# A change to a kernel

A Trainium2 kernel in raw Bass. Each change is traced through the code before it is run; then its result is given, and at the end why.

## The inputs

From the reference program:

~~~python
kernel_name = 'mk_perceiver_d1_seqx_r4_7f30c4'
~~~

The reference program's inputs, by name, type and shape:

~~~text
x: float32 [16, 64, 256]
ctx_1024: float32 [16, 1024, 256]
L0_xattn_cos: float32 [1024, 32]
L0_xattn_sin: float32 [1024, 32]
L0_xattn_ln_lat_g: float32 [256]
L0_xattn_ln_lat_b: float32 [256]
L0_xattn_ln_ctx_g: float32 [256]
L0_xattn_ln_ctx_b: float32 [256]
L0_xattn_Wq: float32 [256, 1024]
L0_xattn_Wkv: float32 [256, 2048]
L0_xattn_Wo: float32 [1024, 256]
L0_xattn_bo: float32 [256]
L0_attn_Wqkv: float32 [768, 256]
L0_attn_bqkv: float32 [768]
L0_attn_Wout: float32 [256, 256]
L0_attn_bout: float32 [256]
L0_attn_proj: float32 [16, 16, 64]
L0_ffn_Wg: float32 [256, 8]
L0_ffn_W1: float32 [8, 256, 1024]
L0_ffn_b1: float32 [8, 1024]
L0_ffn_W2: float32 [8, 1024, 256]
L0_ffn_b2: float32 [8, 256]
~~~

## The kernel

This version passes the check below. Parts that the changes do not touch are left out, as marked.

~~~python
from contextlib import ExitStack
import numpy as np
import concourse.bass as bass
from concourse import mybir
F32 = mybir.dt.float32
F32R = mybir.dt.float32r
U32 = mybir.dt.uint32
I32 = mybir.dt.int32
ALU = mybir.AluOpType
ACT = mybir.ActivationFunctionType
P = 128
B, N, D = 16, 64, 256
S = 1024
H, DH = 16, 64
HALF = DH // 2
INNER = H * DH
KC = D // P
PAIRS = H // 2
ST = S // P
TOK = B * N
TT = TOK // P
STEPS = B * PAIRS
QUADS = STEPS // 4
HT = ST // 2
HALF_S = S // 2
# ... lines 26 to 40 left out
AH, AD, AM = 16, 16, 64
# ... lines 42 to 44 left out
def build(nc, x, ctx_1024, cos, sin, lat_g, lat_b, ctx_g, ctx_b, Wq, Wkv, Wo, bo, Wqkv, bqkv, Wout, bout, proj,
          Wg, W1, b1, W2, b2, out):
    with ExitStack() as ctx:
# ... lines 48 to 64 left out
        with ExitStack() as turning:
            xt = sb("xt", [P, D // HALF, HT, HALF], F32, turning)
# ... lines 67 to 79 left out
        before = sb("before", [P, TT + 1, E])
# ... lines 81 to 84 left out
        wk_hi = sb("wk_hi", [P, KC, INNER], F32R, xattn)
        wk_lo = sb("wk_lo", [P, KC, INNER], F32R, xattn)
# ... lines 87 to 92 left out
        xc = sb("xc", [P, 3, 2, HT, D], F32R, xattn)
# ... lines 94 to 117 left out
        p_hi = sb("p_hi", [P, 2, 2, HT, D], F32R, xattn)
        with ExitStack() as rounding:
            pr = sb("pr", [P, 2, 2, HT, D], F32, rounding)
        p_lo = sb("p_lo", [P, 2, 2, HT, D], F32R, xattn)
        xl = raw[:, 1]
        qo = sb("qo", [P, PAIRS, TOK], F32, xattn)
# ... lines 124 to 180 left out
        wo = sb("wo", [P, PAIRS, D], F32, lin)
# ... lines 182 to 198 left out
        bank = ctx.enter_context(nc.psum_tensor("bank", [P, 8, 512], F32))
        flat = bank[:].rearrange("p a b -> p (a b)")
        psK, psS = flat[:, 0:1024], flat[:, 1024:2048]
        psZ, psT = (bank[:, 6], bank[:, 7]), bank[:, 5]
# ... lines 203 to 238 left out
        q_ps, q_act = sem("q_ps"), sem("q_act")
# ... lines 240 to 245 left out
        z_ps, zt_done, o_ps, o_half, o_sum, o_done = (
            sem(n) for n in ("z_ps", "zt_done", "o_ps", "o_half", "o_sum", "o_done"))
        part_hi_done, part_lo_done, h_split = sem("part_hi_done"), sem("part_lo_done"), sem("h_split")
        y_ps, y_done, bo_ld, x2_ld, xbo_done = (sem(n) for n in ("y_ps", "y_done", "bo_ld", "x2_ld", "xbo_done"))
        def wait(eng, s, count):
            if count > 0:
                eng.wait_ge(s, count)
        def there(j):
            return 0 <= j < STEPS
        def due(j, first):
            return j >= first and (j - first) % 4 == 0 and (j - first) // 4 < QUADS
        def expert_of(eng, g):
            return eng.value_load(group_expert[0:1, g:g + 1], min_val=0, max_val=E - 1)
        def tile_at(n):
            return n // HT % 3, n % HT
        def tile_cols(whole, t):
            return whole.rearrange("p k (i t s) -> p k i t s", t=HT, s=HALF)[:, :, :, t]
        def by_tile(whole):
            return whole.rearrange("p (t i s) -> p t i s", t=HT, s=HALF)
# ... lines 265 to 277 left out
        def half_of(j):
            return 2 * (j // PAIRS) + j % 4 // 2
        def pairs_of(j):
            return [j % PAIRS // 4 * 4 + j % 2 * 2 + a for a in range(2)]
        def last_key(h):
            return h // 2 * PAIRS + 5 + h % 2 * 2
# ... lines 284 to 297 left out
        def wq_high(n):
            return wq_part(p_hi, n)
        def wq_low(n):
            return wq_part(p_lo, n)
        def lat_parts(part):
            return xc[:, 2, part].rearrange("p t d -> p (t d)").rearrange("p (k n) -> p k n", k=KC)
        def lat_part(part, u):
            return lat_parts(part)[:, :, u * P:(u + 1) * P]
# ... lines 306 to 311 left out
        def _(sp):
            def context(b, i):
                tiles = slice(2 * i, 2 * i + 2)
# ... lines 315 to 317 left out
            for i in range(2):
                half = slice(i * TT // 2, (i + 1) * TT // 2)
# ... lines 320 to 336 left out
            def step(j):
                h = half_written(j)
                if h:
                    sp.wait_ge(xt_done, HT * (h - 1))
                    wait(sp, xt_moved, 80 * (h - 2))
# ... lines 342 to 344 left out
                if due(j, 6):
                    n = (j - 6) // 4
                    sp.wait_ge(zt_done, 2 * n + 2)
                    wait(sp, lsum_ld, 64 * n)
                    sp.dma_start(l_parts[:], zt[P - 1:P, KC - 1].rearrange("o (p e) -> o p e", e=4)).then_inc(lsum_ld, 16)
                if there(j + 4):
                    i = j % 2
                    sp.wait_ge(kw_done, 2 * (j + 5))
                    wait(sp, kr_done, j + 3)
# ... lines 354 to 356 left out
                if due(j, 7):
# ... lines 358 to 365 left out
                if due(j, 8):
                    n = (j - 8) // 4
                    sp.wait_ge(lsum_ld, 64 * n + 32)
                    wait(sp, o_done, n)
# ... lines 370 to 376 left out
            for j in range(STEPS + 5):
# ... lines 378 to 384 left out
                if j in (STEPS - 14, STEPS - 12):
                    i = (j - STEPS + 14) // 2
                    half = slice(i * TT // 2, (i + 1) * TT // 2)
                    sp.wait_ge(x_lo_done, TILES - 2 * ST + (i + 1) * HT)
                    sp.wait_ge(xt_done, TILES - 3 * ST + (i + 1) * HT)
# ... lines 390 to 395 left out
                if j in (STEPS - 5, STEPS - 4):
                    half = slice((j - STEPS + 5) * PAIRS // 2, (j - STEPS + 6) * PAIRS // 2)
                    sp.wait_ge(z_ps, STEPS - PAIRS)
# ... lines 399 to 454 left out
        def _(pool):
# ... lines 456 to 466 left out
            for c in range(2):
                t = slice(c * TT // 2, (c + 1) * TT // 2)
# ... lines 469 to 481 left out
            def keys_summed(j):
                if there(j + 2):
                    i = j % 2
                    pool.wait_ge(ku_done, 2 * (j + 3))
                    wait(pool, p_lo_done, j)
# ... lines 487 to 497 left out
            def rows_low(j):
                if there(j + 4):
                    n, t = tile_at(j + 4)
                    pool.wait_ge(x_hi_done, j + 5)
                    pool.tensor_tensor(xc[:, n, 1, t, 0:D - 1], raw[:, (j + 4) // ST % 2, (j + 4) % ST, 0:D - 1], xc[:, n, 0, t, 0:D - 1].bitcast(F32),
# ... lines 503 to 512 left out
            for c in range(2):
                t = slice(c * ST // 2, (c + 1) * ST // 2)
# ... lines 515 to 524 left out
            deviations(-2)
            rows_low(-2)
            keys_summed(-1)
            deviations(-1)
            rows_low(-1)
            for j in range(STEPS):
                keys_summed(j)
                deviations(j)
                rows_low(j)
                if j == STEPS - 2:
                    pool.wait_ge(s_ps, STEPS - 3)
                    pool.memset(vbd[:], 0.0).then_inc(vbd_ones, 1)
                    pool.wait_ge(vbd_ones, 1)
                    for b in range(2):
                        at = b * (AD + 1) + AD
                        pool.memset(vbd[b * N:(b + 1) * N, :, :, at:at + 1], 1.0).then_inc(vbd_ones, 1)
                        pool.wait_ge(vbd_ones, b + 2)
            def moment_scale(c, t):
                pool.wait_ge(l_stats[c], t + 1)
                pool.tensor_tensor(vpe[:, c, t:t + 1], mom[:, c, t, 1:2], cvec[:, 1:2], ALU.add).then_inc(l_var[c], 1)
                pool.wait_ge(l_var[c], t + 1)
                pool.tensor_tensor(rsd[:, c, t:t + 1], vpe[:, c, t:t + 1], cvec[:, 0:1], ALU.pow).then_inc(l_rstd[c], 1)
            def output_bias(t):
                if t == 0:
                    pool.wait_ge(bo_ld, 32)
                pool.wait_ge(xn_done[0], t + 1)
                pool.tensor_tensor(raw[:, 0, t], raw[:, 0, t], bout_all[:], ALU.add).then_inc(x1b_done, 1)
            def scatter(t):
                if t == 0:
                    pool.wait_ge(fill_st, 16 * (QUADS + 1))
                pool.wait_ge(slot_done, t + 1)
                if t == EARLY_TILES:
                    for g in range(EARLY):
                        pool.wait_ge(xs_ld[g], 16)
                pool.wait_ge(second_done, t + 1)
                for k in range(TOPK):
                    pool.indirect_dma_start(x_slots, bass.IndirectOffsetOnAxis(ap=slot[:, k, t:t + 1], axis=0), xn_all[:, k, t], None).then_inc(scattered, 16)
            moment_scale(0, 0)
            output_bias(0)
            moment_scale(0, 1)
            for s in range(TT + 1):
                if 2 <= s <= TT - 2:
                    moment_scale(0, s + 1)
                if 0 <= s - 1:
                    moment_scale(1, s - 1)
                if 0 <= s - 2:
                    scatter(s - 2)
                if s == 0:
                    moment_scale(0, 2)
                if s + 1 < TT:
                    output_bias(s + 1)
            def add_rows(g):
                pool.wait_ge(ys_done, g + 1)
                if g >= 1:
                    pool.wait_ge(ys_st, 16 * g)
                pool.indirect_dma_start(acc, bass.IndirectOffsetOnAxis(ap=result_no[:, g % 2:g % 2 + 1], axis=0), ys[:, g % 2], None,
                                        bounds_check=TOK - 1, oob_is_err=False, compute_op=ALU.add).then_inc(ys_st, 16)
            pool.wait_ge(acc_st, 16 * TT)
            add_rows(0)
            scatter(TT - 1)
            for g in range(1, GROUPS):
                add_rows(g)
        @block.scalar
        def _(act):
            act.wait_ge(fill_done, 2)
            for f, tab in enumerate((ctab, stab)):
                act.wait_ge(tab_ps, f + 1)
                act.copy(tab[:], (psK, psS)[f]).then_inc(tab_done, 1)
            act.wait_ge(tab_ps, 3)
            act.copy(vecs[:].rearrange("p v k -> p (v k)"), psZ[0][:, 0:4 * KC]).then_inc(vec_done, 1)
            def lat_turned(t):
                act.wait_ge(latT_ps, t + 1)
                for k in range(1 if t < TT // 2 else KC):
                    last = act.activation(latT[:, k, t * P:(t + 1) * P], lat_bank(t, k), ACT.Identity,
                                          bias=vecs[:, 1, k:k + 1], scale=vecs[:, 0, k:k + 1])
                last.then_inc(latT_done, 1)
            def key_weights(k):
                act.wait_ge(wk_ld, 16)
                act.copy(wk_hi[:, k], wk_raw[:, k]).then_inc(wk_hi_done, 1)
            def biases():
# ... lines 605 to 611 stand in the diff
                if c == KC - 1:
                    wait(act, lsum_ld, 64 * n - 48)
                act.copy(zt[:, c], psZ[c]).then_inc(zt_done, 1)
            def normalised(j):
                for n in stats_at(j - 1):
                    i = n % 2
                    x_ = raw[:, n // ST % 2, n % ST]
                    act.wait_ge(shift_done, n + 1 - ST)
                    if n == ST:
                        act.wait_ge(xhat_done, ST)
                    act.activation(x_, x_, ACT.Identity, bias=shift[:, i:i + 1], scale=rstd[:, i:i + 1]).then_inc(xhat_done, 1)
            def rows_high(j):
                if there(j + 4):
                    n, t = tile_at(j + 4)
                    act.wait_ge(xhat_done, j + 5)
                    if t == 0 and j + 4 >= 3 * HT:
                        h = (j + 4) // HT - 3
                        act.wait_ge(z_ps, h // 2 * PAIRS + h % 2 * 2 + 6)
                    act.copy(xc[:, n, 0, t, 0:D - 1], raw[:, (j + 4) // ST % 2, (j + 4) % ST, 0:D - 1]).then_inc(x_hi_done, 1)
            def context_high(t):
                n, at = tile_at(t)
                low = tile_cols(low_as_read(n), at)
                act.wait_ge(xT_ps, t + 1)
                for k in range(KC):
                    last = act.activation(low[:, k], psT[:, k * P:(k + 1) * P].rearrange("p (i s) -> p i s", s=HALF), ACT.Identity,
                                          bias=vecs[:, 3, k:k + 1], scale=vecs[:, 2, k:k + 1])
                last.then_inc(ctf_done, 1)
                act.wait_ge(ctf_done, t + 1)
                act.copy(tile_cols(ct[:, n, 0], at), low).then_inc(ct_hi_done, 1)
            def half_high(h):
                low = low_as_read(h)
                act.wait_ge(xt_moved, 80 * (h - 1))
                for k in range(KC):
                    last = act.activation(low[:, k], low[:, k], ACT.Identity, bias=vecs[:, 3, k:k + 1], scale=vecs[:, 2, k:k + 1])
                last.then_inc(ctf_done, 1)
                act.wait_ge(ctf_done, ST + h - 1)
                act.copy(ct[:, h % 3, 0], low).then_inc(ct_hi_done, HT)
            def exponential(j):
                act.wait_ge(s_ps, j + 1)
                wait(act, z_ps, j // 2 * 2 - 2)
                act.activation(step_part(pr, j).rearrange("p (t h c) -> p h t c", h=2, c=P), heads[j % 2].rearrange("p h (t c) -> p h t c", c=P),
                               ACT.Exp, scale=SCALE).then_inc(exp_done, 1)
            def weights_high(j):
# ... lines 655 to 662 stand in the diff
                    wait(act, o_done, n)
                    act.copy(o_part[:], out_bank(n)).then_inc(o_half, 1)
                if j == STEPS - 2:
                    weights_turned(3)
                    weights_turned(4)
# ... lines 668 to 673 stand in the diff
                if half_written(j - 1):
                    half_high(half_written(j - 1))
                loads(j)
                if j == STEPS - 4:
                    act.wait_ge(tab_ps, 4)
                    act.copy(vecs2[:], bank[:, 1, 0:E * FT + 4]).then_inc(vec_done, 1)
                    weights_turned(0)
                if j == STEPS - 2:
                    weights_turned(5)
                    weights_turned(6)
# ... lines 684 to 691 stand in the diff
                if j == STEPS - 3:
                    weights_turned(1)
                    weights_turned(2)
                if j == STEPS - 1:
                    weights_turned(7)
            def loads(j):
                if j >= -1 and j % 2 == 1 and (j + 1) // PAIRS + 2 < B:
                    b, i = (j + 1) // PAIRS + 2, (j + 1) % PAIRS // 2
                    if j + 1 < ST:
                        act.wait_ge(xT_ps, j + 3)
                    else:
                        act.wait_ge(xt_done, j + 3 - ST)
                    act.wait_ge(x_lo_done, j + 3)
                    tiles = slice(2 * i, 2 * i + 2)
                    act.dma_start(raw[:, b % 2, tiles], ctx_1024[b].rearrange("(p t) d -> p t d", t=ST)[:, tiles]).then_inc(ctx_ld[i], 16)
                if there(j) and j % 4 == 0:
                    act.dma_start(x_slots[j * N:(j + 4) * N, :].rearrange("(r p) d -> p r d", p=P), fill[:].unsqueeze(1).to_broadcast([P, 2, D + 2])).then_inc(fill_st, 16)
                if j == 1:
                    act.dma_start(x_slots[E * TOK:, :], fill[:]).then_inc(fill_st, 16)
                if j in (STEPS - 10, STEPS - 9):
                    r = j - STEPS + 10
                    act.wait_ge(xt_moved, 80 * (2 * B - 3) + 64)
                    for h in range(2):
                        act.dma_start(wout_raw[:, r, h * P:(h + 1) * P].rearrange("p (g d) -> p g d", d=AD),
                                      Wout[r * P:(r + 1) * P, :].rearrange("p (g h d) -> p h g d", h=2, d=AD)[:, h]).then_inc(wout_ld, 16)
                if j == STEPS - 8:
                    act.dma_start(bo_all[:], bo.partition_broadcast(P)).then_inc(bo_ld, 16)
                    act.dma_start(bout_all[:], bout.partition_broadcast(P)).then_inc(bo_ld, 16)
            def weights_turned(n):
                act.wait_ge(lw_ps, n + 1)
                w, c = (woutT, n) if n < 2 else (wqkvT, n - 2)
                act.copy(w[:, :, c * P:(c + 1) * P], bank[:, n % 2, 0:D].rearrange("p (k c) -> p k c", k=KC)).then_inc(lw_done, 1)
            def queries(g, c):
                act.wait_ge(q_ps, PAIRS * c + g + 1)
                act.copy(qo[:, g, c * 512:(c + 1) * 512], q_bank(g, c)).then_inc(q_act, 1)
            def latents_high(u):
                act.wait_ge(latT_done, TT // 2 + u + 1)
                act.copy(lat_part(0, u), latT[:, :, (TT // 2 + u) * P:(TT // 2 + u + 1) * P]).then_inc(part_hi_done, 1)
            def latents_normalised(t):
                act.wait_ge(xl_nmr_done, 2 * (t // (TT // 2)) + 2)
                act.activation(xl[:, t], xl[:, t], ACT.Identity, bias=xl_nmr[:, t:t + 1], scale=xl_rsd[:, t:t + 1]).then_inc(xl_norm_act, 1)
            latents_normalised(2)
            latents_normalised(3)
            act.wait_ge(vec_done, 1)
            for t in range(TT // 2):
                lat_turned(t)
            act.copy(bcol[:], vecs[:, 3].unsqueeze(2).to_broadcast([P, KC, HALF])).then_inc(vec_done, 1)
            for t in range(TT // 2, TT):
                latents_normalised(t)
            act.wait_ge(wq_ld, 16)
            for n in range(PAIRS // 2):
                act.copy(wq_high(n), wq_raw[:, :, n * 2 * P:(n + 1) * 2 * P]).then_inc(part_hi_done, 1)
            key_weights(0)
            key_weights(1)
            for g in range(7):
                queries(g, 0)
                if g < TT // 2:
                    lat_turned(TT // 2 + g)
                if g == 5:
                    biases()
                if g >= 3:
                    latents_high(g - 3)
                if g >= 1:
                    context_high(g - 1)
            rows_high(-4)
            context_high(6)
            act.wait_ge(w_last_ld, 32)
            act.activation(w_last[:], w_last[:], ACT.Identity, scale=g_last[:]).then_inc(bias_done, 1)
            queries(7, 0)
            context_high(7)
            normalised(-4)
            queries(0, 1)
            rows_high(-3)
            queries(1, 1)
            normalised(-3)
            rows_high(-2)
            queries(2, 1)
            normalised(-2)
            rows_high(-1)
            queries(3, 1)
# ... lines 772 to 870 left out
        def _(dve):
            for c, v in ((2, -0.5), (3, EPS)):
                dve.memset(consts[:, c:c + 1], v)
            for part in range(2):
                last = dve.memset(xc[:, 0:2, part, :, D - 1:D].bitcast(F32), 1.0 - part)
# ... lines 876 to 895 left out
            def key_weights(k):
                dve.wait_ge(wk_ld, 16)
                dve.wait_ge(wk_hi_done, k + 1)
                dve.tensor_tensor(wk_lo[:, k], wk_raw[:, k], wk_hi[:, k].bitcast(F32), ALU.subtract).then_inc(wk_lo_done, 1)
            def value_weights(k):
                rows = slice(0, P if k == 0 else P - 1)
# ... lines 902 to 918 left out
            def blocks_turned(j):
                for n in stats_at(j - 2):
                    dve.wait_ge(xhat_done, n + 1)
                    if n % HT == 0:
                        wait(dve, xt_moved, 80 * (n // HT - 3) + 64)
                    dve.transpose(xt[:, :, n % HT], raw[:, n // ST % 2, n % ST].rearrange("p (k s) -> p k s", s=HALF)).then_inc(xt_done, 1)
            def clamped(j):
                if there(j):
# ... lines 927 to 937 left out
            def weights_low(j):
                if there(j):
                    dve.wait_ge(p_hi_done, j + 1)
                    dve.tensor_tensor(step_part(p_lo, j), step_part(pr, j), step_part(p_hi, j).bitcast(F32), ALU.subtract).then_inc(p_lo_done, 1)
            def keys_turned(j, a):
                if there(j + 4):
                    i, f = j % 2, j % 4 // 2
                    cols, places = slice(a * 512, (a + 1) * 512), slice(f * HALF_S, (f + 1) * HALF_S)
                    dve.wait_ge(k_ps, 2 * (j + 4) + a + 1)
                    if a == 0:
                        if j >= -2:
                            dve.wait_ge(sw_ld[i], 64 * ((j + 2) // 2 + 1))
                        wait(dve, s_ps, j + 1)
                    keys_ = psK[:, cols].rearrange("p (i t s) -> p t i s", t=HT, s=HALF)
                    dve.tensor_tensor(by_tile(kw[:, i, cols]), keys_, by_tile(stab[:, places]), ALU.mult).then_inc(kw_done, 1)
                    dve.tensor_tensor(by_tile(kr_at(j)[:, cols]), keys_, by_tile(ctab[:, places]), ALU.mult).then_inc(ku_done, 1)
# ... lines 954 to 957 left out
            def half_low(h):
                dve.wait_ge(ct_hi_done, HT * (h + 1))
                dve.tensor_tensor(ct[:, h % 3, 1], low_as_read(h), ct[:, h % 3, 0].bitcast(F32), ALU.subtract).then_inc(ct_lo_done, HT)
            def two_steps(j):
# ... lines 962 to 968 left out
                if due(j, 10):
# ... lines 970 to 972 left out
                if due(j + 1, 7):
# ... lines 974 to 981 left out
            for t in range(ST):
                if t % 2 == 0:
                    dve.wait_ge(ctx_ld[t // 2], 16)
                if t % HT == 0:
                    dve.wait_ge(xl_nmr_done, 2 * (t // HT) + 2)
# ... lines 987 to 992 left out
            def latents_low(u):
                dve.wait_ge(part_hi_done, PAIRS // 2 + u + 1)
                dve.tensor_tensor(lat_part(1, u), latT[:, :, (TT // 2 + u) * P:(TT // 2 + u + 1) * P], lat_part(0, u).bitcast(F32),
                                  ALU.subtract).then_inc(part_lo_done, 1)
            for n in range(ST):
                dve.wait_ge(rstd_done, (n // HT + 1) * ST)
# ... lines 999 to 1055 left out
            def values(t):
# ... lines 1057 to 1060 left out
                for b in range(2):
                    rows, at = slice(b * N, (b + 1) * N), b * (AD + 1)
# ... lines 1063 to 1139 left out
            for j in range(0, STEPS, 2):
                two_steps(j)
                if j == 2:
                    dve.wait_ge(q_ps, 2 * PAIRS)
                    for part in range(2):
                        last = dve.memset(xc[:, 2, part, :, D - 1:D].bitcast(F32), 1.0 - part)
# ... lines 1146 to 1275 left out
            def split(g, c):
# ... lines 1277 to 1282 left out
                half = slice(c * FT // 2 * ROWS, (c + 1) * FT // 2 * ROWS)
# ... lines 1284 to 1289 left out
                if g == EARLY:
                    dve.wait_ge(w_ps, TT)
                if g >= EARLY + 2:
                    dve.wait_ge(e_ps, g - 1)
                dve.wait_ge(part_hi_done, TT + g - EARLY + 1)
                dve.tensor_tensor(w2_lo[g % 2][:], w2_all[:, bass.ds(e, 1)].rearrange("p o f d -> p (o f) d"),
                                  w2_hi[g % 2][:].bitcast(F32), ALU.subtract).then_inc(part_lo_done, 1)
            second_low(EARLY)
            rows_turned(EARLY + 1)
            split(EARLY, 0)
            split(EARLY, 1)
            for g in range(EARLY + 1, GROUPS - 2):
                split(g, 0)
                second_bias(g - 1)
                numbers_of(g - 1)
                split(g, 1)
                rows_turned(g + 1)
                weighted_rows(g - 1)
                second_low(g)
            second_low(GROUPS - 2)
            second_bias(GROUPS - 3)
            rows_turned(GROUPS - 1)
            split(GROUPS - 2, 0)
            numbers_of(GROUPS - 3)
            weighted_rows(GROUPS - 3)
            split(GROUPS - 2, 1)
            second_bias(GROUPS - 2)
            second_low(GROUPS - 1)
            numbers_of(GROUPS - 2)
            weighted_rows(GROUPS - 2)
            split(GROUPS - 1, 0)
            split(GROUPS - 1, 1)
            second_bias(GROUPS - 1)
            numbers_of(GROUPS - 1)
            weighted_rows(GROUPS - 1)
        @block.tensor
        def _(pe):
            pe.wait_ge(ident_done, 2)
            pe.wait_ge(crep_done, 1)
            for f in range(2):
                for t in range(ST):
                    last = pe.transpose((psK, psS)[f][:, t * P:(t + 1) * P], crep[:, f, t], ident[:])
                last.then_inc(tab_ps, 1)
            pe.wait_ge(vec_ld, 64)
            pe.transpose(psZ[0][:, 0:4 * KC], vec_rows[:], ident[0:4 * KC, 0:4 * KC]).then_inc(tab_ps, 1)
            def turn_lat(t):
                if t < 2:
                    pe.wait_ge(xl_norm, t + 1)
                else:
                    pe.wait_ge(xl_norm_act, t - 1)
                if t == 0:
                    pe.wait_ge(tab_done, 2)
                    pe.wait_ge(vec_done, 1)
                if t >= TT // 2:
                    pe.wait_ge(latT_done, (1, 2, 5, 6)[t - TT // 2])
                for k in range(KC):
                    last = pe.transpose(lat_bank(t, k), xl[:, t, k * P:(k + 1) * P], ident[:])
                last.then_inc(latT_ps, 1)
            def scores(j):
                if there(j):
                    pe.wait_ge(kr_done, j + 1)
                    wait(pe, exp_done, j - 1)
                    at = j // PAIRS * N
                    banks = heads[j % 2].rearrange("p h (t n) -> p h t n", n=N)
                    for t in range(HT):
                        for a, g in enumerate(pairs_of(j)):
                            for c in range(2):
                                cols = slice(a * 512 + t * P + c * N, a * 512 + t * P + (c + 1) * N)
                                for h in range(2):
                                    rows = slice(h * DH, (h + 1) * DH)
                                    last = pe.matmul(banks[c * N:(c + 1) * N, h, t * 2 + a], kr_at(j)[rows, cols], qo[rows, g, at:at + N],
                                                     start=True, stop=True)
                    last.then_inc(s_ps, 1)
            def keys(j):
                if there(j):
                    h = half_of(j)
                    for a, g in enumerate(pairs_of(j)):
                        w = slice(g * P, (g + 1) * P)
                        wait(pe, ku_done, 2 * (j - 1) + a + 1)
                        if a == 0:
# ... lines 1370 to 1376 stand in the diff
            def turn_context(j):
                if 0 <= j < ST:
                    pe.wait_ge(xhat_done, j + 1)
                    wait(pe, ctf_done, j)
                    for k in range(KC):
                        last = pe.transpose(psT[:, k * P:(k + 1) * P], raw[:, j // ST % 2, j % ST, k * P:(k + 1) * P], ident[:])
# ... lines 1383 to 1406 stand in the diff
                wait(pe, o_half, n)
                if n < QUADS - 2:
                    pe.wait_ge(ku_done, 8 * n + 24)
                else:
                    pe.wait_ge(exp_done, STEPS)
                if n == QUADS - 1:
                    pe.wait_ge(xnT_done, 1)
                if n == 0:
                    pe.wait_ge(wv_done, 2)
                    pe.wait_ge(bias_ld, 32)
                    pe.wait_ge(q_act, 2 * PAIRS)
                for i in range(4):
                    g = quad_cols(n)[1] + i
                    for k in range(KC):
                        for h in range(2):
                            last = pe.matmul(out_bank(n)[h * DH:(h + 1) * DH, i * N:(i + 1) * N], wv[:, k, g * P + h * DH:g * P + (h + 1) * DH],
                                             zt[:, k, (i // 2 * 4 + h * 2 + i % 2) * N:(i // 2 * 4 + h * 2 + i % 2 + 1) * N], start=(k == 0), stop=(k == KC - 1))
                last.then_inc(o_ps, 1)
            def two_steps(j):
                if due(j, 8):
                    outputs((j - 8) // 4)
                scores(j)
                scores(j + 1)
                keys(j + 4)
                sums(j - 2)
                keys(j + 5)
                sums(j - 1)
            def queries(g, c):
                if g == 0:
                    pe.wait_ge(latT_done, (c + 1) * TT // 2)
                    if c == 0:
                        pe.wait_ge(latT_dve, TT // 2)
                        pe.wait_ge(tab_done, 2)
                        pe.wait_ge(wq_ld, 16)
                if c == 0 and g >= 4:
                    pe.wait_ge(q_act, g - 3)
                if c == 1:
                    pe.wait_ge(q_act, (7, 8, 8, 8, 11, 12, 13, 14)[g])
                if c == 0:
                    for k in range(KC):
                        last = pe.matmul(q_bank(g, 0), wq_raw[:, k, g * P:(g + 1) * P], latT[:, k, 0:512], start=(k == 0), stop=(k == KC - 1))
                else:
                    pe.wait_ge(part_lo_done, g // 2 + 5)
                    w = slice(g % 2 * P, (g % 2 + 1) * P)
                    parts = [(l, r, k) for k in range(KC) for l, r in ((wq_high(g // 2), 0), (wq_high(g // 2), 1), (wq_low(g // 2), 0))]
                    for m, (l, r, k) in enumerate(parts):
                        last = pe.matmul(q_bank(g, 1), l[:, k, w], lat_parts(r)[:, k], start=(m == 0), stop=(m == len(parts) - 1))
                last.then_inc(q_ps, 1)
            def biases():
                pe.wait_ge(wv_ld, 16)
                pe.wait_ge(vec_done, 2)
                pe.wait_ge(latT_done, TT // 2)
                for k in range(KC):
                    for c in range(2):
                        last = pe.matmul(bank[c * HALF:(c + 1) * HALF, 4, :], bcol[:, k], wv[:, k, c * 512:(c + 1) * 512], start=(k == 0), stop=(k == KC - 1))
                last.then_inc(bias_ps, 1)
            for t in range(TT // 2):
                turn_lat(t)
            for g in range(7):
                if g == 5:
                    biases()
                queries(g, 0)
                if g < TT // 2:
                    turn_lat(TT // 2 + g)
                if g >= 1:
                    turn_context(g - 1)
            pe.wait_ge(q_act, 6)
            pe.wait_ge(wk_lo_done, 2)
            keys(0)
            turn_context(6)
            keys(1)
            queries(7, 0)
            turn_context(7)
            queries(0, 1)
            queries(1, 1)
            keys(2)
            queries(2, 1)
            keys(3)
            queries(3, 1)
            pe.wait_ge(q_act, PAIRS + 2)
# ... lines 1487 to 1509 left out
            def project_heads(t, first, end):
# ... lines 1511 to 1515 left out
                if first == 0 and t == 2:
                    pe.wait_ge(zt_done, 2 * QUADS - 1)
                if first == 0 and t >= 3:
                    pe.wait_ge(y_done, t)
                for g in range(first, end):
                    last = pe.matmul(y_bank(t), qo[:, g, t * P:(t + 1) * P], wo[:, g], start=(g == 0), stop=(g == PAIRS - 1))
                if end == PAIRS:
# ... lines 1523 to 1552 left out
            project_heads(0, 0, PAIRS)
# ... lines 1554 to 1559 left out
            project_heads(1, 0, PAIRS)
# ... lines 1561 to 1580 left out
            def features(t):
# ... lines 1582 to 1589 left out
                for x_ in range(4):
                    for r in range(4):
                        rows = slice(r * HALF, (r + 1) * HALF)
                        last = pe.matmul(bank[:, r, x_ * P:(x_ + 1) * P], feat_w[rows, x_ % 2], qkT[rows, t % 2, x_], start=True, stop=True)
                last.then_inc(f_ps, 1)
            def products(t):
                pe.wait_ge(f_done, 2 * (t + 1))
                for g in range(APAIRS):
                    for b in range(2):
                        for h in range(2):
                            rows, cols = slice(h * AM, (h + 1) * AM), slice(b * N, (b + 1) * N)
                            last = pe.matmul(bank[cols, h, g * N:(g + 1) * N], feat_k[rows, t % 2, g % 4, g // 4, cols], feat_q[rows, t % 2, g % 4, g // 4, cols],
# ... lines 1602 to 1640 left out
            def rank(t):
# ... lines 1642 to 1644 left out
                pe.matmul(bank[:, 7, 0:E], square[:], picked[:, t], start=True, stop=False, skip_group_check=True)
                pe.matmul(bank[:, 7, 0:E], ones[:], before[:, t], start=False, stop=True, skip_group_check=True).then_inc(rank_ps, 1)
# ... lines 1647 to 1653 left out
            for s in range(TT):
# ... lines 1655 to 1664 left out
                if 3 <= s <= TT - 2:
                    project_heads(s + 1, 5, PAIRS)
# ... lines 1667 to 1740 left out
            def rows_out_parts(g, first, end):
# ... lines 1742 to 1745 left out
                for f in range(first, end):
                    if f == FT // 2:
                        pe.wait_ge(h_split, 4 * (g - EARLY + 1))
                    rows = slice(f * ROWS, (f + 1) * ROWS)
# ... lines 1750 to 1788 left out
~~~

## The check

Each version is built for the chip and then run in the instruction-level simulator with its race detector on. The run must end, and the outputs must be finite and agree with the reference within bounds. A version can fail by a data race, a semaphore race, a deadlock, NaN or inf, wrong values, a read of memory that it has not written, or a refusal by the build. The simulator fills memory that was never written with NaN and refuses most reads of bytes that still belong to an earlier tile.

## Change 1, to the kernel above

~~~diff
--- before.py
+++ after.py
@@ -605,7 +605,7 @@
                 act.wait_ge(bias_ps, 1)
                 act.copy(bias_rows[:], bank[0:DH, 4, :]).then_inc(bias_done, 1)
             def sum_out(n, c):
-                act.wait_ge(z_ps, 4 * n + 3 + c)
+                act.wait_ge(z_ps, 4 * n + 4)
                 wait(act, o_ps, n)
                 if n == 0:
                     act.wait_ge(wv_done, 2)
@@ -655,8 +655,6 @@
                 act.wait_ge(clamp_done, j + 1)
                 act.copy(step_part(p_hi, j), step_part(pr, j)).then_inc(p_hi_done, 1)
             def even_step(j):
-                if due(j, 6):
-                    sum_out((j - 6) // 4, 1)
                 if due(j, 8):
                     n = (j - 8) // 4
                     act.wait_ge(o_ps, n + 1)
@@ -668,6 +666,10 @@
                 if there(j):
                     exponential(j)
                     exponential(j + 1)
+                if due(j, 6):
+                    sum_out((j - 6) // 4, 0)
+                    sum_out((j - 6) // 4, 1)
+                if there(j):
                     weights_high(j)
                 normalised(j)
                 rows_high(j)
@@ -684,8 +686,6 @@
             def odd_step(j):
                 if there(j):
                     weights_high(j)
-                if due(j, 5):
-                    sum_out((j - 5) // 4, 0)
                 normalised(j)
                 rows_high(j)
                 loads(j)
@@ -1370,7 +1370,7 @@
                             pe.wait_ge(ct_lo_done, HT * (h + 1))
                         if a == 1 and due(j, 12):
                             pe.wait_ge(o_half, (j - 12) // 4 + 1)
-                        parts = [(l, r, k) for k in range(KC) for l, r in ((wk_hi, 0), (wk_hi, 1), (wk_lo, 0))]
+                        parts = [(l, r, k) for k in range(KC) for l, r in ((wk_hi, 1), (wk_hi, 0), (wk_lo, 0))]
                         for m, (l, r, k) in enumerate(parts):
                             last = pe.matmul(psK[:, a * 512:(a + 1) * 512], l[:, k, w], ct[:, h % 3, r, k], start=(m == 0), stop=(m == len(parts) - 1))
                         last.then_inc(k_ps, 1)
@@ -1383,24 +1383,23 @@
                     last.then_inc(xT_ps, 1)
             def sums(j):
                 if there(j):
-                    h, c = j // 2, j % 2
+                    h, part = j // 2, j % 2
                     n, f, i = h // 2, h % 2, h % 2
                     slot_ = (h // 4 * 2 + f) % 3
-                    cols = slice(c * P, (c + 1) * P)
                     pe.wait_ge(p_lo_done, 2 * h + 2)
                     pe.wait_ge(x_lo_done, HT * (h // 4 * 2 + f + 1))
-                    if f == 0:
-                        wait(pe, zt_done, 2 * (n - 1) + c + 1)
+                    if f == 0 and part == 0:
+                        wait(pe, zt_done, 2 * n)
                     if j == 0:
                         pe.wait_ge(consts_done, 1)
-                    if j <= 1:
-                        pe.wait_ge(q_act, 2 * PAIRS - 1 + j)
+                        pe.wait_ge(q_act, 2 * PAIRS)
                     if slot_ == 2:
                         pe.wait_ge(consts_done, 2)
-                    parts = [(t, l, r) for t in range(HT) for l, r in ((0, p_hi), (1, p_hi), (0, p_lo))]
+                    parts = [(t, l, r) for t in (2 * part, 2 * part + 1) for l, r in ((0, p_hi), (1, p_hi), (0, p_lo))]
                     for m, (t, l, r) in enumerate(parts):
-                        last = pe.matmul(psZ[c], xc[:, slot_, l, t, cols], r[:, i, :, t], start=(f == 0 and m == 0), stop=(f == 1 and m == len(parts) - 1),
-                                         skip_group_check=True)
+                        for c in range(KC):
+                            last = pe.matmul(psZ[c], xc[:, slot_, l, t, c * P:(c + 1) * P], r[:, i, :, t], start=(f == 0 and part == 0 and m == 0),
+                                             stop=(f == 1 and part == 1 and m == len(parts) - 1), skip_group_check=True)
                     last.then_inc(z_ps, 1)
             def outputs(n):
                 pe.wait_ge(zt_done, 2 * n + 2)
~~~

### Trace

1. The diff in order.
 - `sum_out`: both halves now wait for `z_ps` 4n+4 instead of 4n+3+c.
 - `even_step`: `sum_out(n, 1)` leaves the head. Both calls now sit after the two `exponential`s and before `weights_high(j)`. They touch `psZ`, `zt`, `zt_done`.
 - `odd_step`: `sum_out(n, 0)` leaves `due(j, 5)`.
 - `keys`: the product order becomes (hi,1), (hi,0), (lo,0), reading `ct[..., 1, ...]` first.
 - `sums`: step j now covers two of the four t values for both c, instead of every t for one c. It touches banks 6 and 7, `z_ps`, `zt_done`, `q_act`, `xc`, `p_hi`, `p_lo`.

2. Coverage in `sums`. HT = 4, so part 0 takes t = 0, 1 and part 1 takes t = 2, 3. Each t has three products and each c gets all of them, 6 per step and bank. A quad n covers j = 4n..4n+3 (h = 2n and 2n+1), which gives 24 products per bank, the same set as before. The operands keep their shapes: `xc[:, slot_, l, t, c * P:(c + 1) * P]` is [128,128], and `r[:, i, :, t]` is [128, 2, 256], that is 512 columns, one bank. Only the order in which the products of the two banks are issued differs; within each bank the order of the sum stays, so this regrouping moves no value.

3. Are the accumulation flags right, with two groups open together? `start` is true at f = 0, part = 0, m = 0, once for c = 0 in bank 6 and once for c = 1 in bank 7. The Trainium skill's PSUM page says that `first_mm` clears the bits of the one bank holding the output. The start for bank 7 therefore leaves bank 6 alone, and every later product adds. At j = 4n+1 (part 1) and j = 4n+2 (f = 1, part 0) m = 0 has start False, so the sum carries over. `stop` falls at j = 4n+3, m = 5, on both banks. The flags hold.

4. Does one increment per step cover both banks? `last` is the final c = 1 matmul. The skill's TensorE page states that matmuls complete in program order, so `z_ps` = 4n+4 means that banks 6 and 7 are both finished. `z_ps` still rises by one per step.

5. Who relied on an odd `z_ps` count meaning a whole bank? `sum_out(n, 0)` did, at 4n+3, and it now waits for 4n+4. `exponential` waits for `j // 2 * 2 - 2`: for j = 6 that is 4, so sums 0..3 are done. The buffer i = 1 it overwrites was last read by h = 1, that is sums 2 and 3. `rows_high` waits for `h // 2 * PAIRS + h % 2 * 2 + 6`: for h = 0 it is 6. Half 0 is read by h = 0 and h = 2, the last being sums(5), the sixth increment. For h = 1 it is 8, and sums(7) is the last. The sync queue's `STEPS - PAIRS` = 120 is even, a whole number of quads. All of these name part 1 of a pair, so the split within a pair is invisible to them.

6. Can PE overwrite a `psZ` bank that the scalar engine still copies? At f = 0, part = 0 the wait is `zt_done` 2n. For sums(4), n = 1, it is 2, which means both copies of quad 0 are done. Sums(5) is later on the same queue. Sums(0) waits for nothing there (count 0), but for `q_act` 16, up from 15, so both query banks in that region are drained before both are written. Sums(1) lost its own wait, and the wait in sums(0) precedes it. No bank of 6 and 7 is in use by two engines.

7. Is there a cycle through the moved `sum_out`? Take n = 0. PE `two_steps(6)` issues scores(6), scores(7), keys(10), sums(4). Sums(4) needs `zt_done` 2, from the scalar `even_step(6)` after exponential(6) and exponential(7). Those need `s_ps` 7 and 8, from the scores ahead of sums(4), and `z_ps` 4, from sums(3) in `two_steps(4)`. scores(7) needs `exp_done` 6, that is exponentials 0..5, issued in `even_step(4)`. `sum_out(0, ·)` itself needs `z_ps` 4, already demanded by exponential(6). The chain is acyclic.

8. keys(11) used to run before the `zt_done` 2 wait and now sits behind it. Does the scalar engine need keys(11) before `sum_out(0, 1)`? Everything it passes at that point is exponential(7) or earlier, and scores(7) needs `kr_done` 8, from keys up to 7. No dependence on keys(11) appears. A middle trip, n = 10, j = 46: sums(44) needs `zt_done` 22; exponentials 46 and 47 need scores 46 and 47 and `z_ps` 44, and sums(43) is in `two_steps(44)`. The pattern is the same.

9. The earlier `q_act` 16 at sums(0): keys(7) now waits behind it. Exponential(4) already needs `z_ps` 2, so the scalar engine must have finished its queries before it. Nothing printed on its queue before then waits for keys(7). Where `queries(7, 1)` is issued is left out.

10. Last quad, n = 31, j = 134 = STEPS+6+... needs checking: 4·31+6 = 130 = STEPS+2, so 134 was a miscount. At 130 `there(j)` is false, so no exponentials run, and `sum_out(31, 0)` and `(31, 1)` wait for `z_ps` 128, from sums(127). The old code already called `sum_out(31, 1)` in that even step, so the loop reaches it. `project_heads(2)` waits for `zt_done` 63, which now needs sums(127) rather than sums(126). Both stand in the tail; a position of `project_heads(2)` after both is likely. The exact lines are left out.

11. `outputs(30)` waits for `zt_done` 62 and `exp_done` 128. Both come from `even_step(126)`: exponentials 126 and 127 first, then `sum_out(30, ·)`. The scalar `even_step(128)` then waits for `o_ps` 31. This is in order.

12. `zt` itself: `sum_out` keeps `wait(act, o_ps, n)`, so outputs(n-1) has finished reading. The c = 1 half keeps `lsum_ld` 64n-48, the row DMA of the previous quad. Before the tail, in `even_step(4n+6)` o_ps n comes from outputs(n-1) in `two_steps(4n+4)`, which is earlier. In the sync queue the read of `zt` waits for `zt_done` 2n+2, still both halves.

13. `weights_high` now follows two copies. It needs `clamp_done`, fed by the exponentials ahead of it. Sums(4n+4) needs `p_lo_done` later than this, and the `sum_out` before it does not need `weights_high(4n+6)`. The delay is only time.

14. `keys` reads `ct[..., 1, ...]` first. `pe.wait_ge(ct_lo_done, HT * (h + 1))` stands under `if a == 0`, ahead of `parts`, so it precedes every product. `half_low` waits for `ct_hi_done` before it increments, so part 0 is covered too. The start flag follows m = 0, not an operand. It closes.

15. No fault is found. The riskiest new access is the write of both `psZ` banks in each step while the scalar engine drains the previous quad. It is closed by `wait(pe, zt_done, 2 * n)` and by `z_ps` 4n+4 in `sum_out`. What remains is the omitted tail and prologue order, where a hidden wait could make a cycle. The forecast is a pass.

Verdict before the run: it passes the check (chance of passing: 88 in 100).

### Result

The version passed the check. It also gave the right result on a Trainium2 chip.

## Why change 1 passed

A near version read memory that it had not written, or went out of bounds:

~~~text
RuntimeError: Attempt to read data for sbuf tensor p_hi (id: 67) accessed memory that's potentially conflicting with
  - wq_raw (line 51, 
~~~

From that version to this one:

~~~diff
--- before.py
+++ after.py
@@ -670,4 +670,5 @@
                     sum_out((j - 6) // 4, 0)
                     sum_out((j - 6) // 4, 1)
+                if there(j):
                     weights_high(j)
                 normalised(j)
~~~

The easiest place to break was the insertion into `even_step`. The two `sum_out` calls under `if due(j, 6):` come between the exponentials and `weights_high(j)`, which used to share one `if there(j):`. The second `if there(j):` keeps `weights_high` running at every even j from 0 to 126.

The near version lacks just that line, so by indentation `weights_high(j)` fell under `if due(j, 6):`, which is true only for j = 6, 10, and so on. At j = 0 no `weights_high` wrote `step_part(p_hi, 0)`. `odd_step(1)` still ran `weights_high(1)`, whose increment raised `p_hi_done` to 1, so `weights_low(0)` passed `dve.wait_ge(p_hi_done, j + 1)` and likely read that part of `p_hi`. The message names `p_hi` against `wq_raw`; the reader is not printed. The prologue's `wq_high(n)` copies also write parts of `p_hi`, and `wq_part` and `step_part` are left out, so the refused read may belong to a later skipped even step, such as j = 2. The rule comes from the check: most reads of bytes that still belong to an earlier tile are refused.

The regrouped sums hold because banks 6 and 7 each get one start per quad, and the Trainium skill's PSUM page limits its clearing to the one bank. `wait(pe, zt_done, 2 * n)` and `z_ps` 4n+4 keep the copies and products apart.

The trace in hindsight. Steps 3, 4 and 6 decided the forecast: flags, one increment for both banks, and the `zt_done` wait. Step 10 first wrote "j = 134" and corrected it itself to 130. Step 13 is false where it says that sums(4n+4) needs `p_lo_done` later than `weights_high(4n+6)`: it waits for 4n+6, which is complete with `weights_low(4n+5)`, and the first sums to need `weights_high(4n+6)` is sums(4n+6), with 4n+8. The slip does not change its conclusion on order. Step 13 treated the moved `weights_high` only as a delay and never examined the guard `if there(j):`, the point the near version breaks; step 10 used `there(j)` only for the exponentials. Steps 9 and 10 rested on left-out order, of `queries(7, 1)` and of the loop tail; the simulator result settles that no cycle lies there, and the chip gave the right result.

To carry over. When calls are inserted under a new condition in the middle of a guarded block, check which condition each following call now falls under, and run the first trips where the two conditions differ.
